# A change to a kernel

A Trainium2 kernel in Tile for eight cores. Each change is traced through the code before it is run; then its result is given, and at the end why.

## The inputs

From the reference program:

~~~python
kernel_name = 'mk_xattn_seq_d1_seqx_r4_088bf2'
~~~

The reference program's inputs, by name, type and shape, before any split over the cores:

~~~text
x: bfloat16 [8, 112, 320]
ctx_2048: bfloat16 [8, 375, 512]
fside_S_0: bfloat16 [112]
L0_xattn_W_q: bfloat16 [320, 320]
L0_xattn_W_k: bfloat16 [512, 320]
L0_xattn_W_v: bfloat16 [512, 320]
L0_xattn_W_k_ip: bfloat16 [512, 320]
L0_xattn_W_v_ip: bfloat16 [512, 320]
L0_xattn_W_out: bfloat16 [320, 320]
L0_xattn_b_out: bfloat16 [320]
~~~

## The kernel

This version passes the check below.

~~~python
import numpy as np
import ml_dtypes
from concourse import mybir
from concourse.libnrt import PhysicalAddress, get_dma_mask_from_physical, logical_to_physical_core_id
BF = mybir.dt.bfloat16
F32 = mybir.dt.float32
ACT = mybir.ActivationFunctionType
ALU = mybir.AluOpType
AX = mybir.AxisListType
ET = mybir.EngineType
S, C, T, E = 112, 320, 375, 512
H, DH, NT = 20, 16, 4
TX = T - NT
TP = 384
TCH = [(0, 128), (128, 128), (256, 115)]
TROW = [128, 128, 119]
COFF = [0, 128, 192]
CORES = ("core_a", "core_b", "hbm")
BANK = 2048
W4 = 4 * S
QP = W4 + 16
OP = 8 * S + 16
OCH = [(0, 0), (64, 64), (192, 0)]
G1H = 8
BROW = 64
LO, HI = 1e-15, 1e15
IPLIM = 40.0
GC = 3 * H + H * NT
GOOD = int(np.float32(GC * S).view(np.int32))
def input_shard_spec():
    return {"x": (CORES, None, None), "ctx_2048": (CORES, None, None)}
def _consts():
    m = np.zeros((128, 10), np.float32)
    p = np.arange(128)
    m[:, 0] = 0.25 * ((p // 16) % 2 == 0)
    m[:, 1] = 0.25 * ((p // 16) % 2 == 1)
    m[p, 2 + p // 16] = 1.0
    return m
def kernel(tc, ins, outs):
    nc = tc.nc
    x, ctx, fs = ins["x"], ins["ctx_2048"], ins["fside_S_0"]
    wq, wk, wv = ins["L0_xattn_W_q"], ins["L0_xattn_W_k"], ins["L0_xattn_W_v"]
    wki, wvi, wo, bo = (ins["L0_xattn_W_k_ip"], ins["L0_xattn_W_v_ip"],
                        ins["L0_xattn_W_out"], ins["L0_xattn_b_out"])
    out = outs[0]
    cst_d = nc.inline_tensor(_consts().astype(ml_dtypes.bfloat16), name="cst")
    V, A, P, M = nc.vector, nc.scalar, nc.gpsimd, nc.tensor
    with tc.sbuf_pool(name="sb", bufs=1) as sb, tc.psum_pool(name="ps", bufs=1) as ps:
        def st(shape, dt, name):
            return sb.tile(shape, dt, name=name)
        cnt = [0]
        def pt(bank, shape, dt=F32):
            cnt[0] += 1
            return ps.tile(shape, dt, name=f"ps{cnt[0]}", tag=f"ps{cnt[0]}", offset=bank * BANK)
        cst = st([128, 10], BF, "cst_s")
        hm = st([128, 2], F32, "hm")
        ident = st([128, 128], BF, "ident")
        cx = st([128, 3, E], BF, "cx")
        xs = st([S, C], BF, "xs")
        wqs = st([128, 3, TP], BF, "wqs")
        wos = st([128, 3, C], BF, "wos")
        wks = st([128, 4, TP], BF, "wks")
        wvs = st([128, 4, C], BF, "wvs")
        wkis = st([128, 4, C], BF, "wkis")
        wvis = st([128, 4, C], BF, "wvis")
        fss = st([S, 1], BF, "fss")
        warm = st([128, 512], BF, "warm")
        tiny = st([128, 1], F32, "tiny")
        textT = st([128, 4, TP], BF, "textT")
        xT = st([128, 3, S], BF, "xT")
        qB = st([128, 2, 3, S], BF, "qB")
        kT = st([128, 3, TP], BF, "kT")
        G = st([128, 3, T], BF, "G")
        VA = st([128, 3, H, DH + 1 + NT], BF, "VA")
        ones = st([128, 128], BF, "ones")
        eall = st([128, 3, 3, OP], BF, "eall")
        pall = st([128, 5, 3, QP], BF, "pall")
        kB = st([128, 3, 32], BF, "kB")
        vB = st([128, 3, 80], BF, "vB")
        ipn = st([128, NT], F32, "ipn")
        ipr = st([128, NT], F32, "ipr")
        ipp = st([128, 2, 3, NT], F32, "ipp")
        gw = [st([128, T - i * 128], BF, f"gw{i}") for i in range(2)]
        gm = st([S, GC], BF, "gm")
        cl = st([S, H, 4], F32, "cl")
        bad = st([1, 1], F32, "bad")
        cnts = st([1, GC], F32, "cnts")
        en = [st([S, TX], BF, f"en{i}") for i in range(2)]
        mx = st([S, H], F32, "mx")
        ipsq = st([128, 4, NT], BF, "ipsq")
        cm = st([128, H], F32, "cm")
        ipa = st([S, H, NT], F32, "ipa")
        vw = [st([128, C], BF, f"vw{g}") for g in range(2)]
        txt = st([S, H, DH], BF, "txt")
        pip = [st([S, 128], BF, f"pip{g}") for g in range(2)]
        fsf = st([S, 1], F32, "fsf")
        txtT = st([128, 3, S], BF, "txtT")
        pipT = [st([128, S], BF, f"pipT{g}") for g in range(2)]
        mine = st([S, C], BF, "mine")
        safe = st([S, C], BF, "safe")
        r4 = lambda w: w[:, :].rearrange("(c p) f -> p c f", p=128)
        for i, q in ((0, nc.sync), (1, nc.scalar), (2, nc.sync)):
            n = TROW[i]
            q.dma_start(out=cx[0:n, i, :], in_=ctx[0, i * 128:i * 128 + n, :])
        nc.scalar.dma_start(out=wks[:, :, 0:C], in_=r4(wk))
        nc.sync.dma_start(out=xs[:], in_=x[0])
        nc.sync.dma_start(out=cst[:], in_=cst_d[:, :])
        nc.sync.dma_start(out=wqs[:, 0:2, 0:C], in_=wq[0:256, :].rearrange("(c p) f -> p c f", p=128))
        nc.sync.dma_start(out=wqs[64:128, 2, 0:C], in_=wq[256:320, :])
        nc.sync.dma_start(out=wvs[:], in_=r4(wv))
        nc.sync.dma_start(out=wkis[:], in_=r4(wki))
        nc.sync.dma_start(out=wvis[:], in_=r4(wvi))
        nc.sync.dma_start(out=wos[:, 0, :], in_=wo[0:128, :])
        nc.sync.dma_start(out=wos[64:128, 1, :], in_=wo[128:192, :])
        nc.sync.dma_start(out=wos[:, 2, :], in_=wo[192:320, :])
        nc.sync.dma_start(out=fss[:], in_=fs[:].unsqueeze(1))
        V.memset(warm[:], 0.0)
        V.memset(tiny[:], 1.0)
        P.memset(ident[:], 1.0)
        P.affine_select(ident[:], ident[:], pattern=[[-1, 128]], compare_op=ALU.is_equal, fill=0.0,
                        base=0, channel_multiplier=1)
        P.memset(textT[:, :, T:TP], 0.0)
        for i in range(2):
            P.memset(gw[i][:, 0:128], 1.0)
            P.memset(gw[i][:, 128:TX - i * 128], 2.0)
            P.memset(gw[i][:, TX - i * 128:], 1.0)
        P.memset(wqs[0:64, 2, :], 0.0)
        P.memset(ones[:], 1.0)
        P.memset(cm[:], -0.5)
        P.tensor_copy(hm[:], cst[:, 0:2])
        P.tensor_copy(wqs[:, :, C:], wqs[:, :, 256:C])
        P.tensor_copy(wks[:, :, C:], wks[:, :, 256:C])
        P.memset(VA[:, :, :, DH:DH + 1], 1.0)
        P.memset(eall[:, 0:2, :, 8 * S:], 0.0)
        P.memset(eall[:, 2, :, W4:W4 + 16], 0.0)
        P.memset(vB[:], 0.0)
        P.memset(pall[:, :, :, W4:], 0.0)
        P.memset(wos[0:64, 1, :], 0.0)
        P.memset(pip[0][:], 0.0)
        P.memset(pip[1][:], 0.0)
        P.memset(vw[0][:], 0.0)
        P.memset(vw[1][:], 0.0)
        P.memset(pip[1][:, BROW:BROW + 1], 1.0)
        nc.sync.dma_start(out=vw[1][BROW:BROW + 1, :], in_=bo[:].unsqueeze(0))
        with tc.manual_schedule(engines={ET.PE, ET.Activation, ET.DVE}):
            A.preload_act_table_set("natural_log_exp_and_others")
            A.activation(tiny[:], tiny[:], ACT.Exp)
            wp = pt(7, [128, 512])
            for w in (512, 512, 512, 512, 256):
                M.matmul(wp[:, 0:w], lhsT=warm[:, 0:128], rhs=warm[:, 0:w], start=True, stop=True)
            for i in range(3):
                n = TROW[i]
                if i == 0:
                    halves = [(pt(0, [128, 4, 128], BF), 0, 4, V.tensor_copy)]
                else:
                    halves = [(pt(2 * i - 1, [128, 2, 128], BF), 0, 2, V.tensor_copy),
                              (pt(2 * i, [128, 2, 128], BF), 2, 2, A.copy)]
                for p, c0, nc_, ev in halves:
                    for c in range(c0, c0 + nc_):
                        M.transpose(p[:, c - c0, 0:n], cx[0:n, i, c * 128:(c + 1) * 128], ident[0:n, 0:n])
                    ev(textT[:, c0:c0 + nc_, i * 128:i * 128 + n], p[:, :, 0:n])
            def cols(w, c, j):
                return w[:, c, 128 * j:128 * j + 128]
            def kt(j, b, spans=((0, TX),)):
                p = pt(b, [128, TX])
                for t0, t1 in spans:
                    for c in range(4):
                        M.matmul(p[:, t0:t1], lhsT=cols(wks, c, j), rhs=textT[:, c, t0:t1], start=c == 0, stop=c == 3)
                (V.tensor_copy if j else A.copy)(kT[:, j, 0:TX], p[:])
            def gram(i, b, p=None, spans=None, end=True):
                o, n = TCH[i]
                p = p or pt(b, [128, T - o])
                for t0, t1 in spans or ((o, T),):
                    for c in range(4):
                        M.matmul(p[0:n, t0 - o:t1 - o], lhsT=textT[:, c, o:o + n], rhs=textT[:, c, t0:t1],
                                 start=c == 0, stop=c == 3)
                if not end:
                    return p
                if i < 2:
                    V.tensor_tensor(G[0:n, i, o:], p[0:n, :], gw[i][0:n, :], ALU.mult)
                else:
                    V.tensor_copy(G[0:n, i, o:], p[0:n, :])
            def ipnorm():
                n2p = pt(2, [128, NT])
                for c in range(4):
                    M.matmul(n2p[:], lhsT=ones[:], rhs=ipsq[:, c, :], start=c == 0, stop=c == 3)
                V.tensor_scalar(ipn[:], n2p[:], 1e-24, 4.0, ALU.max, ALU.mult)
                P.tensor_tensor(ipr[:], ipn[:], cm[:, 0:NT], ALU.pow)
            def rnd(*steps):
                last = steps == ((2, 2),)
                r0 = 2 if last else 0
                p = pt(r0, [128, 4 - r0, 512])
                for k, (o, i) in enumerate(steps):
                    for r in range(r0, 4):
                        t = r // 2 if (o, i) == (2, 0) else i
                        n = TCH[t][1]
                        M.matmul(p[0:n, r - r0, 2 * S * k:2 * S * (k + 1)].rearrange("p (e s) -> p e s", e=2),
                                 lhsT=kT[32 * r:32 * r + 32, o, t * 128:t * 128 + n],
                                 rhs=qB[32 * r:32 * r + 32, :, o, :], start=True, stop=True)
                for k, (o, i) in enumerate(steps):
                    n = TCH[i][1]
                    v = p[0:n, :, 2 * S * k:2 * S * (k + 1)]
                    if o < 2:
                        d = eall[0:n, o, i, 0:8 * S].rearrange("p (r f) -> p r f", r=4)
                    elif i == 0:
                        d = eall[0:n, o, 0:2, 0:W4].rearrange("p i (r f) -> p i r f", r=2)
                        v = v.rearrange("p (i r) f -> p i r f", i=2)
                    else:
                        d = eall[0:n, o, i, 0:W4].rearrange("p (r f) -> p r f", r=2)
                    A.activation(d, v, ACT.Exp)
            def vproj(i, b):
                o, n = TCH[i]
                p = pt(b, [128, C])
                for c in range(4):
                    M.matmul(p[0:n, :], lhsT=textT[:, c, o:o + n], rhs=wvs[:, c, :], start=c == 0, stop=c == 3)
                A.copy(VA[0:n, i, :, 0:DH], p[0:n, :].rearrange("p (h d) -> p h d", h=H))
                P.tensor_tensor(VA[0:n, i, :, DH + 1:], G[0:n, i, TX:].unsqueeze(1).broadcast_to([n, H, NT]),
                                ipr[0:n, :].unsqueeze(1).broadcast_to([n, H, NT]), ALU.mult)
            def eT(q, i, n):
                b = (q % 2) * W4
                return eall[0:n, q // 2, i, b:b + W4]
            turn = [0]
            def y(q, jj):
                oj, nj = TCH[jj]
                p = pt(4 + turn[0] % 3, [128, W4])
                turn[0] += 1
                for i in range(jj + 1):
                    n = TCH[i][1]
                    M.matmul(p[0:nj, :], lhsT=G[0:n, i, oj:oj + nj], rhs=eT(q, i, n), start=i == 0, stop=i == jj)
                V.tensor_tensor(pall[0:nj, q, jj, 0:W4], eT(q, jj, nj), p[0:nj, :], ALU.mult)
            def av(q, a):
                a0 = 4 * q - (0 if q < 2 else G1H)
                for h in range(4):
                    b = (q % 2) * W4 + h * S
                    for i in range(3):
                        n = TCH[i][1]
                        M.matmul(a[:, a0 + h, :], lhsT=eall[0:n, q // 2, i, b:b + 128], rhs=VA[0:n, i, 4 * q + h, :], start=i == 0, stop=i == 2)
            def psum(q, i):
                n = TCH[i][1]
                P.tensor_tensor(pall[0:n, q, 0, 0:W4], pall[0:n, q, 0, 0:W4], pall[0:n, q, i, 0:W4], ALU.add)
            def nn(q, a, ii=(0,)):
                a0 = 4 * q - (0 if q < 2 else G1H)
                for h in range(4):
                    for i in ii:
                        n = TCH[i][1]
                        M.matmul(a[:, a0 + h:a0 + h + 1], lhsT=pall[0:n, q, i, h * S:h * S + 128], rhs=ones[0:n, 0:1], start=i == ii[0], stop=i == ii[-1])
            def ipproj():
                p = pt(4 + turn[0] % 3, [128, 2, 3, NT])
                turn[0] += 1
                for g, w in ((0, wkis), (1, wvis)):
                    for j in range(3):
                        o = OCH[j][0] if g else COFF[j]
                        for c in range(4):
                            M.matmul(p[:, g, j, :], lhsT=w[:, c, o:o + 128], rhs=textT[:, c, TX:T], start=c == 0, stop=c == 3)
                V.tensor_copy(ipp[:], p[:])
                for j in range(3):
                    for g in range(2):
                        lo = OCH[j][1] if g else 0
                        nh = (128 - lo) // 16
                        c0 = 4 * (OCH[j][0] + lo) // 16
                        d = vB[lo:128, j, c0:c0 + nh * NT] if g else kB[:, j, :]
                        h0 = 2 + lo // 16
                        P.tensor_tensor(
                            d.rearrange("p (h m) -> p h m", m=NT),
                            ipp[lo:128, g, j, :].unsqueeze(1).broadcast_to([128 - lo, nh, NT]),
                            cst[lo:128, h0:h0 + nh].unsqueeze(2).broadcast_to([128 - lo, nh, NT]), ALU.mult)
            def ipscore():
                p = pt(7, [S, H * NT])
                for j in range(3):
                    k0 = 16 if j == 2 else 0
                    for e in range(2):
                        M.matmul(p[:, 32 * j:32 * j + 32 - k0], lhsT=qB[:, e, j, :], rhs=kB[:, j, k0:], start=e == 0, stop=e == 1)
                V.tensor_copy(ipa[:].rearrange("p h m -> p (h m)"), p[:])
            def ipgood(step):
                if step == 0:
                    V.tensor_scalar(cl[:], ipa[:], -IPLIM, IPLIM, ALU.max, ALU.min)
                else:
                    V.tensor_tensor(gm[:, 3 * H:].rearrange("p (h m) -> p h m", m=NT), cl[:], ipa[:], ALU.is_equal)
            def vwmm(g, b):
                h0, nh = (0, G1H) if g == 0 else (G1H, H - G1H)
                p = pt(b, [128, C])
                chunks = (1, 2) if g else (0,)
                for j in chunks:
                    M.matmul(p[0:nh * NT, :], lhsT=vB[:, j, h0 * NT:(h0 + nh) * NT], rhs=wos[:, j, :],
                             start=j == chunks[0], stop=j == chunks[-1])
                A.copy(vw[g][0:nh * NT, :], p[0:nh * NT, :])
            class Grp:
                def __init__(self, g, ab, nb, tag=""):
                    self.g, self.h0, self.nh = g, (0, G1H)[g], (G1H, H - G1H)[g]
                    self.a = pt(ab, [128, self.nh, DH + 1 + NT])
                    self.n = pt(nb, [128, self.nh])
                    t = lambda name, shape: st(shape, F32, f"{name}{g}{tag}")
                    self.D, self.D2, self.L, self.y, self.dn = (t(k, [S, self.nh]) for k in ("D", "D2", "L", "y", "dn"))
                    self.cl = t("cl", [S, 2, self.nh])
                    self.sm = t("sm", [S, self.nh, NT])
                def bc(self, v):
                    return v.unsqueeze(2).broadcast_to([S, self.nh, NT])
                def rsq(self):
                    A.activation(self.L[:], self.n[0:S, :], ACT.Ln)
                    A.activation(self.y[:], self.L[:], ACT.Exp, scale=-0.5)
                def den(self):
                    V.tensor_copy(self.D[:], self.a[0:S, :, DH])
                def inv(self):
                    V.reciprocal(self.dn[:], self.D[:])
                def text(self):
                    V.tensor_tensor(txt[:, self.h0:self.h0 + self.nh, :], self.a[0:S, :, 0:DH],
                                    self.dn[:].unsqueeze(2).broadcast_to([S, self.nh, DH]), ALU.mult)
                def good(self, k, step=(0, 1)):
                    g = gm[:, 3 * self.h0 + k * self.nh:3 * self.h0 + (k + 1) * self.nh]
                    v = (self.D[:], self.n[0:S, :])[k % 2]
                    if 0 in step:
                        if k == 2:
                            V.scalar_tensor_tensor(self.D2[:], self.D[:], 1e-24, self.D[:], ALU.mult, ALU.mult)
                        else:
                            V.tensor_scalar(self.cl[:, k], v, LO, HI, ALU.max, ALU.min)
                    if 1 in step:
                        if k == 2:
                            V.tensor_tensor(g, self.cl[:, 1], self.D2[:], ALU.is_ge)
                        else:
                            V.tensor_tensor(g, self.cl[:, k], v, ALU.is_equal)
                def sem(self):
                    V.tensor_tensor(self.sm[:], self.a[0:S, :, DH + 1:], self.bc(self.y[:]), ALU.mult)
                def add(self):
                    V.tensor_tensor(self.sm[:], self.sm[:], ipa[:, self.h0:self.h0 + self.nh, :], ALU.add)
                def exp(self):
                    A.activation(self.sm[:], self.sm[:], ACT.Exp)
                def tot(self):
                    V.tensor_reduce(self.L[:], self.sm[:], AX.X, ALU.add)
                def itot(self):
                    V.reciprocal(self.L[:], self.L[:])
                def prob(self):
                    V.scalar_tensor_tensor(pip[self.g][:, 0:self.nh * NT].rearrange("p (h m) -> p h m", m=NT),
                                           self.sm[:], fsf[:, 0:1], self.bc(self.L[:]), ALU.mult, ALU.mult)
                def safe_y(self):
                    V.tensor_tensor(self.L[:], self.n[0:S, :], self.dn[:], ALU.mult)
                    V.tensor_tensor(self.L[:], self.L[:], self.dn[:], ALU.mult)
                    V.tensor_scalar(self.L[:], self.L[:], 1e-24, None, ALU.max)
                    P.tensor_tensor(self.y[:], self.L[:], cm[0:S, 0:self.nh], ALU.pow)
                    V.tensor_tensor(self.y[:], self.y[:], self.dn[:], ALU.mult)
                def safe_max(self):
                    V.tensor_reduce(self.D2[:], self.sm[:], AX.X, ALU.max)
                    V.tensor_tensor(self.sm[:], self.sm[:], self.bc(self.D2[:]), ALU.subtract)
            tf = txt[:].rearrange("p h d -> p (h d)")
            def res(po):
                for k in range(2):
                    f = slice(160 * k, 160 * k + 160)
                    M.matmul(po[k][:], lhsT=ident[0:S, 0:S], rhs=xs[:, f], start=True, stop=False)
            def acc(po, l, r, stop=False):
                for k in range(2):
                    M.matmul(po[k][:], lhsT=l, rhs=r[:, 160 * k:160 * k + 160], start=False, stop=stop)
            def outT(b, src, dst, eng):
                p = pt(b, [128, len(src), S], BF)
                for j, t in enumerate(src):
                    M.transpose(p[:, j, :], t, ident[0:S, 0:S])
                for j, t in enumerate(dst):
                    eng(t, p[:, j, :])
            pg = gram(0, 7, spans=((0, 256),), end=False)
            V.tensor_tensor(ipsq[:], textT[:, :, TX:T], textT[:, :, TX:T], ALU.mult)
            p = pt(5, [128, 3, S], BF)
            for j in range(3):
                M.transpose(p[:, j, :], xs[:, COFF[j]:COFF[j] + 128], ident[0:S, 0:S])
            V.tensor_copy(xT[:], p[:])
            kt(0, 0)
            gram(2, 6)
            ipnorm()
            q0 = pt(5, [128, S])
            q1 = pt(4, [128, 2, S])
            for j in range(3):
                for k in range(3):
                    M.matmul(q1[:, j - 1, :] if j else q0[:], lhsT=cols(wqs, k, j), rhs=xT[:, k, :],
                             start=k == 0, stop=k == 2)
            V.tensor_tensor(qB[:, :, 0, :], q0[:].unsqueeze(1).broadcast_to([128, 2, S]),
                            hm[:].unsqueeze(2).broadcast_to([128, 2, S]), ALU.mult)
            for e in range(2):
                A.activation(qB[:, e, 1:3, :], q1[:], ACT.Copy, scale=hm[:, e:e + 1])
            def outT1():
                outT(6, [tf[:, 0:128], pip[0][:]], [txtT[:, 0, :], pipT[0][:]], A.copy)
            def outT2():
                outT(7, [tf[:, 64:192], tf[:, 192:320]], [txtT[:, 1, :], txtT[:, 2, :]], A.copy)
            def proj():
                po = [pt(k, [S, 160]) for k in (0, 1)]
                res(po)
                acc(po, txtT[:, 0, :], wos[:, 0, :])
                acc(po, pipT[0][:], vw[0][:])
                return po
            def proj_end(po):
                outT(5, [pip[1][:]], [pipT[1][:]], V.tensor_copy)
                for j in (1, 2):
                    acc(po, txtT[:, j, :], wos[:, j, :])
            def proj_last(po):
                acc(po, pipT[1][:], vw[1][:], stop=True)
            gram(0, 7, pg, ((256, T),))
            gram(1, 6)
            rnd((0, 0))
            kt(1, 5)
            vproj(0, 7)
            rnd((0, 1), (0, 2))
            y(0, 0), y(1, 0)
            kt(2, 7)
            y(0, 1), y(1, 1)
            psum(0, 1), psum(1, 1)
            rnd((1, 0), (1, 1))
            y(0, 2), y(1, 2)
            psum(0, 2), psum(1, 2)
            rnd((1, 2), (2, 0))
            y(2, 0), y(3, 0)
            ipproj()
            vproj(1, 7)
            y(2, 1), y(3, 1)
            psum(2, 1), psum(3, 1)
            rnd((2, 2))
            vproj(2, 7)
            y(2, 2)
            y(3, 2)
            psum(2, 2), psum(3, 2)
            ipscore()
            y(4, 0)
            g1 = Grp(0, 0, 1)
            g2 = Grp(1, 2, 3)
            y(4, 1)
            ipgood(0)
            ipgood(1)
            y(4, 2)
            V.tensor_copy(fsf[:], fss[:])
            nn(0, g1.n)
            nn(1, g1.n)
            g1.rsq()
            av(0, g1.a)
            av(1, g1.a)
            g1.den()
            nn(2, g2.n)
            nn(3, g2.n)
            av(2, g2.a)
            g1.good(0, (0,))
            g1.inv()
            g1.good(0, (1,))
            g1.sem()
            g1.good(2, (0,))
            g1.add()
            g1.exp()
            nn(4, g2.n, (0, 1, 2))
            g2.rsq()
            g1.good(1, (0,))
            g1.text()
            av(3, g2.a)
            av(4, g2.a)
            vwmm(0, 4)
            g1.tot()
            g1.good(1, (1,))
            g2.sem()
            g1.itot()
            g2.add()
            g2.exp()
            g1.good(2, (1,))
            g1.prob()
            g2.den()
            vwmm(1, 5)
            outT1()
            g2.good(0, (0,))
            g2.inv()
            g2.good(0, (1,))
            g2.text()
            g2.tot()
            g2.good(2, (0,))
            g2.itot()
            g2.good(1, (0,))
            g2.prob()
            g2.good(1, (1,))
            g2.good(2, (1,))
            outT2()
            po = proj()
            fp = pt(4, [1, GC])
            M.matmul(fp[:], lhsT=ones[0:S, 0:1], rhs=gm[:], start=True, stop=True)
            A.activation(cnts[:], fp[:], ACT.Copy, accum_out=bad[:])
            proj_end(po)
            proj_last(po)
            A.copy(mine[:, 0:160], po[0][:])
            V.tensor_copy(mine[:, 160:320], po[1][:])
            good = nc.values_load(bad[:].bitcast(mybir.dt.int32), engines=(ET.PE, ET.Activation, ET.DVE, ET.Pool))
            with tc.If(good < GOOD):
                k = 0
                for o in range(3):
                    for r in range(2 if o == 2 else 0, 4):
                        for e in range(2):
                            h = 16 + 2 * (r - 2) + e if o == 2 else 8 * o + 2 * r + e
                            x0 = (2 * (r - 2) + e if o == 2 else 2 * r + e) * S
                            k += 1
                            p = pt(1 + k % 2, [S, TX])
                            M.matmul(p[:], lhsT=qB[32 * r:32 * r + 32, e, o, :], rhs=kT[32 * r:32 * r + 32, o, 0:TX],
                                     start=True, stop=True)
                            V.tensor_reduce(mx[:, h:h + 1], p[:], AX.X, ALU.max)
                            V.tensor_scalar(mx[:, h:h + 1], mx[:, h:h + 1], -1.0, None, ALU.mult)
                            A.activation(en[k % 2][:], p[:], ACT.Exp, bias=mx[:, h:h + 1])
                            pT = pt(3, [128, 3, S], BF)
                            for i in range(3):
                                c, n = TCH[i]
                                M.transpose(pT[0:n, i, :], en[k % 2][:, c:c + n], ident[0:S, 0:S])
                                V.tensor_copy(eall[0:n, o, i, x0:x0 + S], pT[0:n, i, :])
                s1, s2 = Grp(0, 0, 1, "s"), Grp(1, 2, 3, "s")
                for q in range(5):
                    g = s1 if q < 2 else s2
                    for jj in range(3):
                        y(q, jj)
                    av(q, g.a)
                    nn(q, g.n, (0, 1, 2))
                for g in (s1, s2):
                    g.den()
                    g.inv()
                    g.safe_y()
                    g.text()
                    g.sem()
                    g.add()
                    g.safe_max()
                    g.exp()
                    g.tot()
                    g.itot()
                    g.prob()
                outT1()
                outT2()
                po = proj()
                proj_end(po)
                proj_last(po)
                for k in range(2):
                    V.tensor_copy(safe[:, 160 * k:160 * k + 160], po[k][:])
                P.tensor_copy(mine[:], safe[:])
        every = st([S, 7, C], BF, "every")
        pieces = ((1,), (2, 3), (4, 5), (6, 7))
        with tc.collective(replica_groups=[list(range(8))], shared_outs=[every[:]], sems=len(pieces)) as cc:
            for arm in tc.SwitchCoreId([ET.Pool, ET.SP]):
                me, node = arm.logical % 8, arm.node_id_4
                phys = [logical_to_physical_core_id(arm.logical - me + r, node) for r in range(8)]
                mask = [get_dma_mask_from_physical(f, phys[0]) for f in phys]
                if me:
                    root = PhysicalAddress.from_phys(phys[0], node_id=node)
                    k = [me in ranks for ranks in pieces].index(True)
                    cc.remote_dma(every[:, me - 1, :], mine[:], remote_sem=cc.sems[k], pid=root.pnc,
                                  routing_id=root.rid, dma_engine_mask=mask[me])
                else:
                    cc.wait_entry_barrier(synchronizes=[every[:]])
                    nc.sync.dma_start(out=out[0], in_=mine[:])
                    for k, ranks in enumerate(pieces):
                        a, b = ranks[0], ranks[-1] + 1
                        cc.wait_inc(cc.sems[k], sum(mask[r].bit_count() for r in ranks), acquire=[every[:, a - 1:b - 1, :]])
                        nc.sync.dma_start(out=out[a:b].rearrange("b s c -> s b c"), in_=every[:, a - 1:b - 1, :])
~~~

## The check

Each version is built for the chip and then run in the instruction-level simulator with its race detector on. The run must end, and the outputs must be finite and agree with the reference within bounds. A version can fail by a data race, a semaphore race, a deadlock, NaN or inf, wrong values, a read of memory that it has not written, or a refusal by the build. The simulator fills memory that was never written with NaN and refuses most reads of bytes that still belong to an earlier tile. Tile gives a tile its slot at its first write; tiles of one tag take their slots in the order in which the code first writes them, while other ready work may be reordered; a deadlock over slots is found when the kernel is built.

## Change 1, to the kernel above

~~~diff
--- before.py
+++ after.py
@@ -25,7 +25,7 @@
 BROW = 64
 LO, HI = 1e-15, 1e15
 IPLIM = 40.0
-GC = 3 * H + H * NT
+GC = 5 * H + 2 * H * NT
 GOOD = int(np.float32(GC * S).view(np.int32))
 def input_shard_spec():
     return {"x": (CORES, None, None), "ctx_2048": (CORES, None, None)}
@@ -81,10 +81,10 @@
         ipr = st([128, NT], F32, "ipr")
         ipp = st([128, 2, 3, NT], F32, "ipp")
         gw = [st([128, T - i * 128], BF, f"gw{i}") for i in range(2)]
-        gm = st([S, GC], BF, "gm")
-        cl = st([S, H, 4], F32, "cl")
+        gm = st([S, 2, 5 * (H - G1H) + 1], BF, "gm")
+        gi = st([S, 2, H * NT], BF, "gi")
         bad = st([1, 1], F32, "bad")
-        cnts = st([1, GC], F32, "cnts")
+        cnts = st([S, GC], F32, "cnts")
         en = [st([S, TX], BF, f"en{i}") for i in range(2)]
         mx = st([S, H], F32, "mx")
         ipsq = st([128, 4, NT], BF, "ipsq")
@@ -271,11 +271,10 @@
                     for e in range(2):
                         M.matmul(p[:, 32 * j:32 * j + 32 - k0], lhsT=qB[:, e, j, :], rhs=kB[:, j, k0:], start=e == 0, stop=e == 1)
                 V.tensor_copy(ipa[:].rearrange("p h m -> p (h m)"), p[:])
-            def ipgood(step):
-                if step == 0:
-                    V.tensor_scalar(cl[:], ipa[:], -IPLIM, IPLIM, ALU.max, ALU.min)
-                else:
-                    V.tensor_tensor(gm[:, 3 * H:].rearrange("p (h m) -> p h m", m=NT), cl[:], ipa[:], ALU.is_equal)
+            def ipgood():
+                v = ipa[:].rearrange("p h m -> p (h m)")
+                P.tensor_scalar(gi[:, 0], v, IPLIM, None, ALU.is_le)
+                P.tensor_scalar(gi[:, 1], v, -IPLIM, None, ALU.is_ge)
             def vwmm(g, b):
                 h0, nh = (0, G1H) if g == 0 else (G1H, H - G1H)
                 p = pt(b, [128, C])
@@ -290,14 +289,15 @@
                     self.a = pt(ab, [128, self.nh, DH + 1 + NT])
                     self.n = pt(nb, [128, self.nh])
                     t = lambda name, shape: st(shape, F32, f"{name}{g}{tag}")
-                    self.D, self.D2, self.L, self.y, self.dn = (t(k, [S, self.nh]) for k in ("D", "D2", "L", "y", "dn"))
-                    self.cl = t("cl", [S, 2, self.nh])
+                    self.D, self.D2, self.L, self.y, self.dn, self.N = (t(k, [S, self.nh]) for k in ("D", "D2", "L", "y", "dn", "N"))
                     self.sm = t("sm", [S, self.nh, NT])
                 def bc(self, v):
                     return v.unsqueeze(2).broadcast_to([S, self.nh, NT])
                 def rsq(self):
                     A.activation(self.L[:], self.n[0:S, :], ACT.Ln)
                     A.activation(self.y[:], self.L[:], ACT.Exp, scale=-0.5)
+                def ncopy(self):
+                    A.copy(self.N[:], self.n[0:S, :])
                 def den(self):
                     V.tensor_copy(self.D[:], self.a[0:S, :, DH])
                 def inv(self):
@@ -305,19 +305,17 @@
                 def text(self):
                     V.tensor_tensor(txt[:, self.h0:self.h0 + self.nh, :], self.a[0:S, :, 0:DH],
                                     self.dn[:].unsqueeze(2).broadcast_to([S, self.nh, DH]), ALU.mult)
-                def good(self, k, step=(0, 1)):
-                    g = gm[:, 3 * self.h0 + k * self.nh:3 * self.h0 + (k + 1) * self.nh]
-                    v = (self.D[:], self.n[0:S, :])[k % 2]
-                    if 0 in step:
-                        if k == 2:
-                            V.scalar_tensor_tensor(self.D2[:], self.D[:], 1e-24, self.D[:], ALU.mult, ALU.mult)
-                        else:
-                            V.tensor_scalar(self.cl[:, k], v, LO, HI, ALU.max, ALU.min)
-                    if 1 in step:
-                        if k == 2:
-                            V.tensor_tensor(g, self.cl[:, 1], self.D2[:], ALU.is_ge)
-                        else:
-                            V.tensor_tensor(g, self.cl[:, k], v, ALU.is_equal)
+                def good(self):
+                    n = self.nh
+                    f = gm[:, self.g, 0:5 * n].rearrange("p (k h) -> p k h", k=5)
+                    P.tensor_scalar(f[:, 0], self.N[:], LO, None, ALU.is_ge)
+                    P.tensor_scalar(f[:, 1], self.N[:], HI, None, ALU.is_le)
+                    P.tensor_tensor(self.D2[:], self.D[:], self.D[:], ALU.mult)
+                    P.tensor_scalar(f[:, 2], self.D[:], LO, None, ALU.is_ge)
+                    P.tensor_scalar(self.D2[:], self.D2[:], 1e-24, None, ALU.mult)
+                    P.tensor_scalar(f[:, 3], self.D[:], HI, None, ALU.is_le)
+                    P.tensor_tensor(self.D2[:], self.N[:], self.D2[:], ALU.subtract)
+                    P.tensor_scalar(f[:, 4], self.D2[:], 0.0, None, ALU.is_ge)
                 def sem(self):
                     V.tensor_tensor(self.sm[:], self.a[0:S, :, DH + 1:], self.bc(self.y[:]), ALU.mult)
                 def add(self):
@@ -373,16 +371,19 @@
                             hm[:].unsqueeze(2).broadcast_to([128, 2, S]), ALU.mult)
             for e in range(2):
                 A.activation(qB[:, e, 1:3, :], q1[:], ACT.Copy, scale=hm[:, e:e + 1])
+            def outT0():
+                outT(6, [tf[:, 0:128]], [txtT[:, 0, :]], A.copy)
             def outT1():
-                outT(6, [tf[:, 0:128], pip[0][:]], [txtT[:, 0, :], pipT[0][:]], A.copy)
+                outT(4, [pip[0][:]], [pipT[0][:]], A.copy)
             def outT2():
                 outT(7, [tf[:, 64:192], tf[:, 192:320]], [txtT[:, 1, :], txtT[:, 2, :]], A.copy)
             def proj():
                 po = [pt(k, [S, 160]) for k in (0, 1)]
                 res(po)
                 acc(po, txtT[:, 0, :], wos[:, 0, :])
+                return po
+            def proj_mid(po):
                 acc(po, pipT[0][:], vw[0][:])
-                return po
             def proj_end(po):
                 outT(5, [pip[1][:]], [pipT[1][:]], V.tensor_copy)
                 for j in (1, 2):
@@ -397,18 +398,19 @@
             rnd((0, 1), (0, 2))
             y(0, 0), y(1, 0)
             kt(2, 7)
-            y(0, 1), y(1, 1)
+            y(0, 1)
+            rnd((1, 0), (1, 1))
+            y(1, 1)
             psum(0, 1), psum(1, 1)
-            rnd((1, 0), (1, 1))
             y(0, 2), y(1, 2)
             psum(0, 2), psum(1, 2)
             rnd((1, 2), (2, 0))
             y(2, 0), y(3, 0)
             ipproj()
             vproj(1, 7)
+            rnd((2, 2))
             y(2, 1), y(3, 1)
             psum(2, 1), psum(3, 1)
-            rnd((2, 2))
             vproj(2, 7)
             y(2, 2)
             y(3, 2)
@@ -418,61 +420,56 @@
             g1 = Grp(0, 0, 1)
             g2 = Grp(1, 2, 3)
             y(4, 1)
-            ipgood(0)
-            ipgood(1)
+            ipgood()
             y(4, 2)
             V.tensor_copy(fsf[:], fss[:])
             nn(0, g1.n)
             nn(1, g1.n)
             g1.rsq()
+            g1.ncopy()
+            A.activation(cnts[:, 0:2 * H * NT], gi[:].rearrange("p a b -> p (a b)"), ACT.Copy, accum_out=gm[:, 1, 60:61])
             av(0, g1.a)
             av(1, g1.a)
             g1.den()
+            g1.good()
             nn(2, g2.n)
             nn(3, g2.n)
             av(2, g2.a)
-            g1.good(0, (0,))
             g1.inv()
-            g1.good(0, (1,))
             g1.sem()
-            g1.good(2, (0,))
             g1.add()
-            g1.exp()
             nn(4, g2.n, (0, 1, 2))
             g2.rsq()
-            g1.good(1, (0,))
+            g1.exp()
+            g2.ncopy()
             g1.text()
             av(3, g2.a)
             av(4, g2.a)
             vwmm(0, 4)
+            g2.sem()
+            g2.den()
             g1.tot()
-            g1.good(1, (1,))
-            g2.sem()
-            g1.itot()
             g2.add()
             g2.exp()
-            g1.good(2, (1,))
+            g2.inv()
+            g1.itot()
+            g2.good()
+            g2.text()
+            outT0()
+            vwmm(1, 5)
+            g2.tot()
             g1.prob()
-            g2.den()
-            vwmm(1, 5)
+            g2.itot()
+            po = proj()
+            g2.prob()
+            outT2()
             outT1()
-            g2.good(0, (0,))
-            g2.inv()
-            g2.good(0, (1,))
-            g2.text()
-            g2.tot()
-            g2.good(2, (0,))
-            g2.itot()
-            g2.good(1, (0,))
-            g2.prob()
-            g2.good(1, (1,))
-            g2.good(2, (1,))
-            outT2()
-            po = proj()
-            fp = pt(4, [1, GC])
-            M.matmul(fp[:], lhsT=ones[0:S, 0:1], rhs=gm[:], start=True, stop=True)
-            A.activation(cnts[:], fp[:], ACT.Copy, accum_out=bad[:])
             proj_end(po)
+            fp = pt(4, [1, 61 + 40])
+            M.matmul(fp[:, 0:40], lhsT=ones[0:S, 0:1], rhs=gm[:, 0, 0:40], start=True, stop=True)
+            M.matmul(fp[:, 40:], lhsT=ones[0:S, 0:1], rhs=gm[:, 1, :], start=True, stop=True)
+            A.activation(cnts[0:1, 0:101], fp[:], ACT.Copy, accum_out=bad[:])
+            proj_mid(po)
             proj_last(po)
             A.copy(mine[:, 0:160], po[0][:])
             V.tensor_copy(mine[:, 160:320], po[1][:])
@@ -515,9 +512,11 @@
                     g.tot()
                     g.itot()
                     g.prob()
+                outT0()
                 outT1()
                 outT2()
                 po = proj()
+                proj_mid(po)
                 proj_end(po)
                 proj_last(po)
                 for k in range(2):
~~~

### Trace

1. Hunks in order.
- `GC` becomes 5·20 + 2·20·4 = 260, which alters `GOOD`.
- `gm` becomes [112, 2, 61] BF, `gi` [112, 2, 80] BF is new, the shared `cl` goes, and `cnts` is [112, 260] F32.
- `ipgood` becomes two Pool `tensor_scalar` calls.
- `Grp` loses `cl`, gains `N` and `ncopy`; `good` becomes eight Pool instructions.
- `outT1` is split into `outT0` (bank 6) and `outT1` (bank 4); `proj` is split, giving `proj_mid`.
- Two `rnd` calls move earlier.
- The tail is reordered, with a bf16 `accum_out` into `gm[:, 1, 60:61]` and `fp` of [1, 101] in bank 4.
- The safe branch calls the new names.

2. Does the count still equal `GOOD`? `GOOD` is the bit pattern of float 260·112 = 29120. Group 0 gives 5·8 = 40 flag columns and group 1 gives 5·12 = 60, so 100 columns sum to 11200. Column 60 of `gm[:, 1]` holds the row sum of `gi`, 2·80 = 160 when all pass, and 112·160 = 17920. The sum is 29120. In bf16 160 is exact, as is every integer up to 256, so one miss shows as 159. The count agrees and the `If` is not taken on good data.

3. Is every byte that `fp` reads written? `rhs=gm[:, 0, 0:40]` reads `f` of group 0, 5·8 wide. `rhs=gm[:, 1, :]` reads 61 columns: 60 from group 1's `f`, k = 0 to 4, h = 0 to 11, and column 60 from the ACT accumulator. Columns 40 to 60 of `gm[:, 0]` are never written and never read. `fp[:, 40:]` is 61 wide, matching. Both matmuls set start; the second clears only has_written bits of the bank, and the first group is closed, so no data is lost (the Trainium skill's PSUM page says bits, not data).

4. Pool operands. `ipgood` reads `ipa`, SBUF, written by `V.tensor_copy(ipa[:]...)` in `ipscore()`, which comes earlier. `good` reads `self.N` and `self.D`, both SBUF; `ncopy` reads PSUM on ACT, which is allowed. So no GpSimd instruction touches PSUM. First reads: `g1.ncopy()` and `g1.den()` precede `g1.good()`; `g2.ncopy()` and `g2.den()` precede `g2.good()`. `D2` is written before each read, in the order mult, scale, subtract, compare. All the chain stays on partitions 0 to 111 at the same lanes, so no other Q7 core's partitions are read, and Tile tracks the dependencies.

5. Do the flags mean the same? Formerly, clamp and equality against LO and HI; now two comparisons each. The last is N − 1e-24·D² ≥ 0, formerly clamped N ≥ that product. With D near hundreds the product is about 1e-19, a normal float. The ip test becomes v ≤ 40 and v ≥ −40, the same interval. On good data both forms give ones.

6. The accumulator: `A.activation(cnts[:, 0:2 * H * NT], gi[:]..., ACT.Copy, accum_out=gm[:, 1, 60:61])`. Input and output are both 160 wide; `cnts` has 260 columns. Its output is bf16 where the old `bad` was fp32. Could the build refuse a low-precision accumulator? The Trainium skill says of ScalarE that the fp32 results are added into the engine's accumulator, and that bf16 or fp32 operands and the accumulator output work; it states no dtype rule for the output column itself. No line printed closes this, so it stays an open risk for a builder refusal. Precision does no harm, by step 2.

7. `cnts` is then rewritten as `cnts[0:1, 0:101]` by ACT, and nothing reads it. Tile tracks both writes, so this is harmless.

8. First `rnd` move. PE now runs y(0,1), rnd((1,0),(1,1)), y(1,1). The rnd takes banks 0 to 3, whose earlier tile is freed by the Exp of rnd((0,1),(0,2)), already ahead on ACT. It needs `kT[:, 1]` from `kt(1, 5)`, earlier. Its Exp writes `eall` o = 1, while y(1,1) reads o = 0. The `turn` counter is moved only by `y` and `ipproj`, whose order is unchanged, so banks 4 to 6 rotate as before. Second move: rnd((2,2)) takes banks 2 and 3 after rnd((1,2),(2,0)), and `kt(2, 7)` is done; y(2,1) reads o = 1. Neither makes a cycle.

9. Tail by engine, looking for a circular wait.
- PE: nn0, nn1, av0, av1, nn2, nn3, av2, nn4, av3, av4, vwmm0, outT0, vwmm1, proj, outT2, outT1, proj_end, fp, proj_mid, proj_last.
- ACT: g1.rsq, g1.ncopy, gi sum, g2.rsq, g1.exp, g2.ncopy, vw0, g2.exp, txtT0, vw1, txtT1 and txtT2, pipT0, fp sum, `mine`.
- DVE: g1.den, inv, sem, add, text, g2.sem, g2.den, g1.tot, g2.add, g2.inv, g1.itot, g2.text, g2.tot, g1.prob, g2.itot, g2.prob, pipT1, `mine`.

The gi sum waits on Pool's `ipgood`, which needs only `ipa`. g1.exp behind g2.rsq waits on nn4, which PE reaches without waiting for g1.exp. g2.exp needs g2.add, behind g1.tot, which needs g1.exp, earlier on ACT. Each wait points backward. Pool is outside `manual_schedule(engines={ET.PE, ET.Activation, ET.DVE})`, so its order may change, but all dependences follow program order and a topological order exists.

10. Banks in the tail. Bank 0 (`g1.a`) is last read by `g1.text`, and bank 1 (`g1.n`) by `g1.ncopy`, both before `proj()` takes them. Bank 4: vwmm0, freed by `A.copy(vw[0]...)`; outT1, freed by the pipT0 copy; then `fp`, whose PE matmul waits for that copy, while ACT has nothing between that needs `fp`. Bank 5: vwmm1, then proj_end's transpose. Bank 6: outT0 after the last y there. Bank 7: `ipscore`, then outT2. Same-bank accesses by two engines are serialised by Tile.

11. The projection sum: res start, txtT0, txtT1, txtT2, pipT0, pipT1 with stop, each once in banks 0 and 1; transposes between them lie in banks 7, 4 and 5, so their clearing of bits does not touch po. `outT0` reads `tf[:, 0:128]`, heads 0 to 7, exactly g1.text; outT2 follows g2.text. The bias row, `pip[1][:, 64]`, lies beyond 48 prob columns.

12. Safe branch: outT0, outT1, outT2, proj, proj_mid, proj_end, proj_last add the same six terms. `N` of the safe groups is allocated but never touched. Names `N0`, `N1`, `N0s`, `N1s` and `gi` are new and distinct; six names unpack from six keys. SBUF growth is around a kilobyte per partition in a pool far below the limit.

13. Weighing. Count, order, banks and operand memories close. The riskiest new access is the bf16 accumulator `accum_out=gm[:, 1, 60:61]`; its value is closed by 160 being exact and column 60 being read only by `gm[:, 1, :]` after it, while its legality is closed by no printed line. A refusal by the build is the chief alternative, Pool `tensor_scalar` comparisons a smaller one. The forecast is a pass.

Verdict before the run: it passes the check (chance of passing: 70 in 100).

### Result

The version was refused by the build.

~~~text
ValueError: Not accumulating in float32! This might be a precision bug. Fix or silence `with nc.allow_low_precision(reason=...):`
~~~

## Trying a fix

Step 6 asked whether the build could refuse a low-precision accumulator; "Not accumulating in float32!" answers it for `accum_out=gm[:, 1, 60:61]`, since `gm` is BF. A repair needs an F32 accumulator column, then an exact cast into column 60, keeping `gm` BF for the matmul.

~~~diff
--- before.py
+++ after.py
@@ -84,4 +84,5 @@
         gm = st([S, 2, 5 * (H - G1H) + 1], BF, "gm")
         gi = st([S, 2, H * NT], BF, "gi")
+        gs = st([S, 1], F32, "gs")
         bad = st([1, 1], F32, "bad")
         cnts = st([S, GC], F32, "cnts")
@@ -428,5 +429,6 @@
             g1.rsq()
             g1.ncopy()
-            A.activation(cnts[:, 0:2 * H * NT], gi[:].rearrange("p a b -> p (a b)"), ACT.Copy, accum_out=gm[:, 1, 60:61])
+            A.activation(cnts[:, 0:2 * H * NT], gi[:].rearrange("p a b -> p (a b)"), ACT.Copy, accum_out=gs[:])
+            P.tensor_copy(gm[:, 1, 60:61], gs[:])
             av(0, g1.a)
             av(1, g1.a)
~~~

`gs` accumulates in F32, and the Pool copy rounds only at the end: 160 is exact in BF, so the total stays 29120. The copy waits only on the ACT sum, which needs `ipgood`, so no wait turns back. One small SBUF tile is added. The remaining risk is a second fault that the refusal hid, such as the Pool comparisons or the reordered tail. Chance of passing: 80 in 100.

The patched version passed the check.

The run confirms that the build accepts the patched version and that its outputs agree, in the simulator and not on a chip. The patch cures the fault for the check: the sum is float32 before the cast. It undoes nothing of the change, but adds one Pool copy on the way to `fp`. The other `accum_out` writes `bad`, which is F32, so no second place needs mending. Every count from 0 to 160 is exact in BF, so the patch removes the refused dtype and not a wrong value. "A repair needs an F32 accumulator column" says too much: the message also offers `nc.allow_low_precision`, which no run tried. No run tested the other hunks alone.

## Why change 1 failed

The rule comes from the build's message: an activation whose `accum_out` is not float32 is refused unless low precision is explicitly allowed. It looks at the declared dtype and not at the values, so exactness is no defence. Before the change the kernel's only `accum_out` went to `bad`, declared F32, and the bfloat16 flags were summed by a matmul into an F32 tile in PSUM.

On a chip. The build refuses this version, so no program exists and nothing reaches a chip.

The trace in hindsight. Step 6 reached the right line and asked the right question, "Could the build refuse a low-precision accumulator?", then left it as an open risk; step 13 forecast a pass over it. The page that step 6 leaned on describes what the engine does with bf16 or fp32 operands, which does not settle what the builder permits. The printed code held a sign: the earlier kernel's only `accum_out` went to `bad`, declared F32, while `gm` is declared BF.

Step 3's "the second clears only has_written bits of the bank" holds, and the counts of 260, 101 and 29120 recount correctly. Step 13 also names Pool `tensor_scalar` comparisons as a smaller risk of refusal; the patched version keeps them and passes, so they were no fault. Step 12's SBUF growth of "around a kilobyte" is too high: the added `gi`, `N` and wider `cnts`, less the dropped `cl` tiles and the narrower `gm`, come to 284 bytes per partition before padding. Its conclusion that the pool has room stands.

To carry over. When a change points an activation's `accum_out` at a new tile, look up that tile's declared dtype: this builder refuses an activation's `accum_out` in anything but float32 unless low precision is explicitly allowed, even where the value would be exact.
